# A change to a kernel

A Trainium2 kernel in raw Bass. Each change is traced through the code before it is run; then its result is given, and at the end why.

## The inputs

The reference program's inputs, by name, type and shape:

~~~text
x: float32 [2, 512, 512]
ctx_1024: float32 [2, 8192, 512]
L0_xattn_hW: float32 [512, 512]
L0_xattn_hb: float32 [512]
L0_xattn_cW: float32 [512, 512]
L0_xattn_cb: float32 [512]
L0_xattn_qW: float32 [512, 512]
L0_xattn_qb: float32 [512]
L0_xattn_kW: float32 [512, 512]
L0_xattn_kb: float32 [512]
L0_xattn_vW: float32 [512, 512]
L0_xattn_vb: float32 [512]
L0_xattn_oW: float32 [512, 512]
L0_xattn_ob: float32 [512]
L0_attn_A_log: float32 [512, 16]
L0_attn_B_param: float32 [512, 16]
L0_attn_C_param: float32 [512, 16]
L0_attn_log_dt: float32 [512]
L0_attn_in_w: float32 [1024, 512]
L0_attn_in_b: float32 [1024]
L0_attn_out_w: float32 [512, 512]
L0_attn_out_b: float32 [512]
L0_attn_ln_g: float32 [512]
L0_attn_ln_b: float32 [512]
L0_ffn_gate_w: float32 [512, 8]
L0_ffn_gate_b: float32 [8]
L0_ffn_expert_w: float32 [8, 512, 512]
L0_ffn_expert_b: float32 [8, 512]
~~~

## The kernel

This version passes the check below. Parts that the changes do not touch are left out, as marked.

~~~python
from contextlib import ExitStack
import concourse.bass as bass
from concourse import mybir
F32 = mybir.dt.float32
F32R = mybir.dt.float32r
I32 = mybir.dt.int32
ALU = mybir.AluOpType
ACT = mybir.ActivationFunctionType
AX_X = mybir.AxisListType.X
P = 128
B, S, D = 2, 512, 512
T = D // P
L = 8192
BLOCKS = L // P - T
CH = 512
NCH = L // CH
NS = 16
E = 8
UN = 8
STEPS = NCH * T
TRIPS = STEPS // UN
SCANS = NS * T
# ... lines 23 to 25 left out
SCALE = float(D) ** -0.5
LOWEST = -3.0e38
PASSES = ((0, 0), (0, 1), (1, 0))
EXPM1_DOUBLINGS = 8
RSQRT_SEED = float(0x5F3759DF)
# ... lines 31 to 52 stand in the diff
ROUNDED_KINDS = ("xT0", "xT1", "qWT", "x_to_q", "kWT", "q_to_ctx", "qc0", "vWT", "ctx_to_v", "oWT", "ctx_to_x",
                 "pooledT", "inT0", "inT1", "outT", "ffnT", "normT", "ctx0T")
ROUND = {name: k for k, name in enumerate(n for n in JOBS if n.split(".")[0] in ROUNDED_KINDS)}
# ... lines 56 to 62 stand in the diff
LOADS += [("out_w@0", 0)]
for _b in range(B):
    LOADS += [(f"W{_e}@{_b}", _e % 2) for _e in range(E)] + [("out_w@1", 0)] * (_b == 0)
BUF, LANDED = {}, {}
# ... lines 67 to 70 left out
def build(nc, x, ctx_in, hW, hb, cW, cb, qW, qb, kW, kb, vW, vb, oW, ob, A_log, B_param, C_param, log_dt,
          in_w, in_b, out_w, out_b, ln_g, ln_b, gate_w, gate_b, expert_w, expert_b, out):
    with ExitStack() as ctx:
        def sb(name, shape, dt=F32):
            return ctx.enter_context(nc.sbuf_tensor(name, shape, dt))
        def sem(name):
            return ctx.enter_context(nc.semaphore(name))
        hlA, hlB, hlC, hlD, hlE, hlF = (sb(f"hl_{n}", [P, 2, T, D], F32R) for n in "ABCDEF")
# ... lines 79 to 81 left out
        ctx_to_x = hlE
        weights_hl = [hlA, hlB]
        vbias_hl = sb("vbias_hl", [P, 2, T], F32R)
        kbias_hl = sb("kbias_hl", [P, 2, T, 2], F32R)
        probsT = [sb(f"probsT{n}", [P, 2, T, P], F32R) for n in range(2)]
        stage = [sb(f"stage{n}", [P, T, D]) for n in range(2)]
        probs = [sb(f"probs{n}", [P, CH]) for n in range(2)]
        rows = sb("rows", [P, T, D])
        qc1 = sb("qc1", [P, T, S])
        xb = sb("xb", [P, B, T, D])
        uT = sb("uT", [P, T, S])
# ... lines 93 to 106 stand in the diff
        gate_hl = sb("gate_hl", [P, 2, T, E], F32R)
        gbB = sb("gbB", [P, E])
        desc = sb("desc", [P, E])
        logit = sb("logit", [P, T, E])
        pick = sb("pick", [P, T, E])
# ... lines 112 to 132 left out
        ssm_w = sb("ssm_w", [P, 4, T, NS])
        dtv = sb("dtv", [P, T])
        abar = sb("abar", [P, NS, T])
# ... lines 136 to 142 stand in the diff
        stored = sem("stored")
        ident_zero, ident_ready, desc_ready = sem("ident_zero"), sem("ident_ready"), sem("desc_ready")
        filled, rounded, evacuated = sem("filled"), sem("rounded"), sem("evacuated")
        split_hi, split_done = sem("split_hi"), sem("split_done")
        gated, kept_hi, kept_split = sem("gated"), sem("kept_hi"), sem("kept_split")
        rows_ready = sem("rows_ready")
        link_done = sem("link_done")
        vectors_ready, ssm_exp, gate_ready, kbias_ready = (sem(n) for n in (
            "vectors_ready", "ssm_exp", "gate_ready", "kbias_ready"))
        vbias_ready, bias_row_ready = sem("vbias_ready"), sem("bias_row_ready")
        x_biased, resid_ready, resid_biased = sem("x_biased"), sem("resid_ready"), sem("resid_biased")
        z_gated, y_zeroed, onehot_ready = sem("z_gated"), sem("y_zeroed"), sem("onehot_ready")
        sums_zeroed, inbias_ready, in_lnb = sem("sums_zeroed"), sem("inbias_ready"), sem("in_lnb")
        scores_ready, stat_done, max_ready, dmax_ready, probs_ready, alpha_ready = (sem(n) for n in (
# ... lines 157 to 160 left out
        pv_ready, sums_updated = sem("pv_ready"), sem("sums_updated")
        scanned, scaled, summed = sem("scanned"), sem("scaled"), sem("summed")
        odd_scanned, odd_summed = sem("odd_scanned"), sem("odd_summed")
        block = ctx.enter_context(nc.Block())
        def matrix(w):
            return w.rearrange("(t p) n -> p t n", p=P)
# ... lines 167 to 170 left out
        def wait_pos(eng, s, base, value):
            if not isinstance(value, int) or value > 0:
                eng.wait_ge(s, value + base)
# ... lines 174 to 176 left out
                body(t, False, False)
            body(n - 1, False, True)
        @block.sync
# ... lines 180 to 191 stand in the diff
                sp.wait_ge(filled, JOB[f"ctx0T.3@{b}"] + 1)
                for c in range(2, NCH):
                    if c > 2:
                        sp.wait_ge(cT_ready, blocks + T * (c - 2))
                    sp.wait_ge(nat_split, base + T * (c - 1))
                    load(f"chunk{c}@{b}", ctx_rows[b * NCH + c])
                for c in range(2):
                    sp.wait_ge(cT_ready, blocks + BLOCKS - T + T * c)
                    sp.wait_ge(nat_split, base + STEPS - T + T * c)
                    load(f"in{c}@{b}", matrix(in_w[c * D:(c + 1) * D]))
            def expert_loads(b):
                sp.wait_ge(filled, JOB[f"outT.3@{b}"] + 1)
# ... lines 204 to 242 left out
        def _(pe):
            def open_bank(name):
                n = JOB[name]
                if n >= NBANK:
                    pe.wait_ge(evacuated, n - NBANK + 1)
                return bank[BANK[n]]
            def product(dst, lhs, k, rhs):
                for t in range(T):
                    for a, c in PASSES:
                        last = nc.tensor.matmul(dst, lhs[:, a, t, k * P:(k + 1) * P], rhs[:, c, t, :],
                                                start=(t == 0 and (a, c) == PASSES[0]),
                                                stop=(t == T - 1 and (a, c) == PASSES[-1]))
                return last
# ... lines 256 to 259 left out
            def evacuated_from(name):
                pe.wait_ge(evacuated, JOB[name] + 1)
# ... lines 262 to 269 left out
            def row_transposes(name, src, first):
                for k in range(T):
                    pe.wait_ge(rows_ready, first + k // 2)
                    dst = open_bank(name.replace("#", str(k)))
                    for t in range(T):
                        last = nc.tensor.transpose(dst[:, t * P:(t + 1) * P], src[:, k, t * P:(t + 1) * P], ident[:])
                    last.then_inc(filled, 1)
            def products(name, lhs, rhs):
                for k in range(T):
                    job = name.replace("#", str(k))
                    product(open_bank(job)[:], lhs, k, rhs).then_inc(filled, 1)
            def prepare():
                pe.wait_ge(ident_ready, 1)
                pe.wait_ge(in_stage[0], LANDED["qW"])
                transposes("qWT.#", stage[0])
                pe.wait_ge(in_vec, 16 * 7)
                nc.tensor.transpose(open_bank("vectors")[:, 0:32], vrows[:], ident[0:32, 0:32]).then_inc(filled, 1)
                row_transposes("xT0.#", rows, ROWS["x0"])
                split_of("hW")
                evacuated_from("qWT.3")
                products("x_to_q.#", hlB, hlA)
                pe.wait_ge(in_k, 16)
# ... lines 292 to 298 stand in the diff
                products("q1.#", hlC, hlD)
                kept_split_of("q0")
                evacuated_from("q_to_ctx.3")
                products("qc0.#", hlB, hlA)
                pe.wait_ge(in_v, 16)
                transposes("vWT.#", yT)
# ... lines 305 to 320 stand in the diff
                evacuated_from("oWT.3")
                pe.wait_ge(vbias_ready, 1)
                dst = open_bank("x_bias")
                for t in range(T):
                    for a, c in PASSES:
# ... lines 326 to 328 left out
                last.then_inc(filled, 1)
                products("ctx_to_x.#", hlB, hlC)
                products("qo0.#", hlA, hlC)
                pe.wait_ge(in_stage[0], LANDED["chunk0@0"])
                transposes("ctx0T.#@0", stage[0])
                products("qo1.#", hlF, hlC)
            def attention(b, jobs_before):
                base, blocks = b * STEPS, b * BLOCKS
                load0 = [LANDED[f"chunk0@{b}"], LANDED[f"chunk1@{b}"]]
                def context_block(t, u):
                    par, dd = (u // T + 1) % 2, u % T
# ... lines 340 to 343 left out
                def scores(t, u):
                    par, q = u // T % 2, u % T
# ... lines 346 to 356 left out
                def weigh(t, u):
                    par = u // T % 2
# ... lines 359 to 370 left out
                def trip(t, first, last):
                    for u in range(UN):
# ... lines 373 to 375 left out
                        if first and u == 1:
                            pe.wait_ge(evacuated, jobs_before)
# ... lines 378 to 383 left out
                pe.wait_ge(evacuated, jobs_before - T)
                trips(pe, TRIPS, trip)
                turn_probs(TRIPS - 1, UN - 1)
                weigh(TRIPS - 1, UN - 2)
                pe.wait_ge(in_stage[0], LANDED[f"in0@{b}"])
                pe.wait_ge(cT_split, blocks + BLOCKS)
# ... lines 390 to 409 stand in the diff
                if b == 0:
# ... lines 411 to 427 stand in the diff
                dst = open_bank(f"onehotT@{b}")
                for k in range(T):
                    last = nc.tensor.transpose(dst[0:E, k * P:(k + 1) * P], onehot[:, k, :], ident[:])
                last.then_inc(filled, 1)
                evacuated_from(f"onehotT@{b}")
                for k in range(T):
                    dst = open_bank(f"expert_bias.{k}@{b}")
                    nc.tensor.matmul(dst[:], onehotT[:, k * P:(k + 1) * P], eb[:], start=True, stop=True).then_inc(filled, 1)
                job0, split0 = JOB[f"expert.0@{b}"], SPLIT[f"W0@{b}"]
                with pe.Fori(0, MTRIPS) as t:
                    for u in range(UN):
                        if u % T == 0:
                            pe.wait_ge(split_done, t * UN + (split0 + u + T))
                        pe.wait_ge(evacuated, t * UN + (job0 + u - NBANK + 1))
# ... lines 442 to 454 left out
        def _(act):
# ... lines 456 to 461 left out
            def round_rows(name, slot):
                for k in range(T):
                    job = name.replace("#", str(k))
                    act.wait_ge(filled, JOB[job] + 1)
                    nc.scalar.activation(slot[:, 0, :, k * P:(k + 1) * P],
                                         bank[BANK[JOB[job]]][:].rearrange("p (t q) -> p t q", t=T), ACT.Copy).then_inc(rounded, 1)
            def round_scaled(name, slot):
                for k in range(T):
                    job = name.replace("#", str(k))
                    act.wait_ge(filled, JOB[job] + 1)
                    nc.scalar.activation(slot[:, 0, k, :], bank[BANK[JOB[job]]][:], ACT.Copy,
                                         scale=vecs[:, 20 + k:21 + k]).then_inc(rounded, 1)
# ... lines 474 to 517 left out
            def attention(b, jobs_before, scan):
                base, blocks = b * STEPS, b * BLOCKS
                load0 = [LANDED[f"chunk0@{b}"], LANDED[f"chunk1@{b}"]]
                def natural(t, u):
                    g = u + 2
                    par, j = g // T % 2, g % T
# ... lines 524 to 527 left out
                def context_block(t, u):
                    par, dd = (u // T + 1) % 2, u % T
# ... lines 530 to 535 left out
                def exponentials(t, u):
# ... lines 537 to 539 left out
                    act.wait_ge(max_ready, t * UN + (base + u + 1))
                    nc.scalar.activation(probs[u % 2][:], sbank[u % 2][:], ACT.Exp, bias=nbias[:, q:q + 1], scale=SCALE,
                                         accum_out=rsum[:, q:q + 1]).then_inc(probs_ready, 1)
                    act.wait_ge(dmax_ready, t * UN + (base + u + 1))
                    nc.scalar.activation(alpha[:, q:q + 1], dmax[:, q:q + 1], ACT.Exp, scale=SCALE).then_inc(alpha_ready, 1)
                def trip(t, first, last):
                    for u in range(UN):
# ... lines 547 to 550 left out
                            turned_probs(*((t, u - 1) if u else (t - 1, UN - 1)))
                        if first and scan and u == T:
                            gates(0)
# ... lines 554 to 607 stand in the diff
            middle(0)
# ... lines 609 to 614 stand in the diff
            mix_experts(1, False)
        @block.vector
        def _(dve):
            links = [0]
            def link(ins):
                links[0] += 1
                ins.then_inc(link_done, 1)
                dve.wait_ge(link_done, links[0])
            def lo_job(name, slot, k):
                dve.wait_ge(rounded, ROUND[name] + 1)
                nc.vector.tensor_tensor(slot[:, 1, k, :], bank[BANK[JOB[name]]][:], slot[:, 0, k, :].bitcast(F32),
                                        ALU.subtract).then_inc(evacuated, 1)
            def lo_jobs(name, slot):
                for k in range(T):
                    lo_job(name.replace("#", str(k)), slot, k)
# ... lines 630 to 636 left out
            def lo_scaled(name, slot):
                for k in range(T):
                    job = name.replace("#", str(k))
                    dve.wait_ge(rounded, ROUND[job] + 1)
                    nc.vector.scalar_tensor_tensor(slot[:, 1, k, :], bank[BANK[JOB[job]]][:], vecs[:, 20 + k:21 + k],
                                                   slot[:, 0, k, :].bitcast(F32), ALU.mult, ALU.subtract).then_inc(evacuated, 1)
            def normalize(src, pair, dst, dst2=None):
                two = slice(2 * pair, 2 * pair + 2)
                norms = 1 if dst2 is None else 2
                for t in (2 * pair, 2 * pair + 1):
                    last = nc.vector.bn_stats(bnst[:, t, :], src[:, t, :])
                link(last)
                for t in (2 * pair, 2 * pair + 1):
                    last = nc.vector.bn_aggr(mv[:, t, :], bnst[:, t, :])
                link(last)
                link(nc.vector.tensor_scalar(var[:, 0, two], mv[:, two, 1], EPS, None, ALU.add))
                if norms == 2:
                    link(nc.vector.scalar_tensor_tensor(var[:, 1, two], var[:, 0, two], EPS, mv[:, two, 1], ALU.mult, ALU.add))
                v, r, a = (m[:, 0:norms, two] for m in (var, rstd, newton))
                link(nc.vector.tensor_scalar(seed[:, 0:norms, two], v.bitcast(I32), 1, None, ALU.logical_shift_right))
                link(nc.vector.tensor_scalar(r.bitcast(I32), seed[:, 0:norms, two], -1.0, RSQRT_SEED, ALU.mult, ALU.add))
                for _k in range(3):
                    link(nc.vector.tensor_tensor(a, r, r, ALU.mult))
                    link(nc.vector.scalar_tensor_tensor(a, a, -0.5, v, ALU.mult, ALU.mult))
                    link(nc.vector.scalar_tensor_tensor(r, a, 1.5, r, ALU.add, ALU.mult))
                for n, out_rows in ((0, dst),) if dst2 is None else ((1, dst2), (0, dst)):
                    for t in (2 * pair, 2 * pair + 1):
                        last = nc.vector.tensor_scalar(out_rows[:, t, :], src[:, t, :], mv[:, t, 0:1], rstd[:, n, t:t + 1],
                                                       ALU.subtract, ALU.mult)
                    if n == norms - 1:
                        last.then_inc(rows_ready, 1)
                return last
            def keep_and_split(name, make, src, slot):
                for k in range(T + 1):
                    if k < T:
                        make(k)
                    if k > 0:
                        dve.wait_ge(kept_hi, KEPT[name] + k)
                        nc.vector.tensor_tensor(slot[:, 1, k - 1, :], src[:, k - 1, :], slot[:, 0, k - 1, :].bitcast(F32),
                                                ALU.subtract).then_inc(kept_split, 1)
            def folded_bias(dst, w, v, own):
                for t in range(T):
                    link(nc.vector.tensor_tensor_reduce(h[0][:], w[:, t, :], v[:], 1.0, 0.0, ALU.mult, ALU.add,
                                                        dst[:, t:t + 1]))
                return nc.vector.tensor_tensor(dst, dst, vecs[:, own:own + T], ALU.add)
            def prepare():
                nc.vector.memset(desc[:], 1.0).then_inc(desc_ready, 1)
# ... lines 684 to 693 stand in the diff
                nc.vector.tensor_copy(dtv[:], vecs[:, 28:32]).then_inc(vectors_ready, 1)
# ... lines 695 to 704 stand in the diff
                dve.wait_ge(in_k, 16)
                link(folded_bias(kbias[:], uT, probs[1], 4))
                for c in range(2):
                    last = nc.vector.tensor_copy(kbias_hl[:, 0, :, c], kbias[:])
                link(last)
# ... lines 710 to 716 left out
                link(nc.vector.tensor_copy(vbias_hl[:, 0], vbias[:]))
                nc.vector.tensor_tensor(vbias_hl[:, 1], vbias[:], vbias_hl[:, 0].bitcast(F32), ALU.subtract).then_inc(vbias_ready, 1)
                lo_jobs("qc0.#", hlD)
                lo_jobs("vWT.#", hlC)
                small_parameters()
# ... lines 722 to 727 stand in the diff
                lo_jobs("ctx_to_v.#", hlB)
                lo_jobs("oWT.#", hlC)
                dve.wait_ge(filled, JOB["x_bias"] + 1)
                nc.vector.tensor_tensor(obB[:], bank[BANK[JOB["x_bias"]]][:], obB[:], ALU.add).then_inc(evacuated, 1)
                lo_jobs("ctx_to_x.#", ctx_to_x)
# ... lines 733 to 736 left out
                folded_bias(inbias[:, T:2 * T], yT, probs[0], 16).then_inc(inbias_ready, 1)
# ... lines 738 to 777 left out
            def attention(b, scan):
                base, blocks = b * STEPS, b * BLOCKS
                def maxima(t, u):
                    par, q = u // T % 2, u % T
                    col = slice(q, q + 1)
# ... lines 783 to 796 left out
                def context_block(t, u):
                    par, dd = (u // T + 1) % 2, u % T
# ... lines 799 to 801 left out
                def sums(t, u):
                    q = u % T
                    col = slice(q, q + 1)
# ... lines 805 to 823 left out
                dve.wait_ge(sums_zeroed, 3 * (b + 1))
                trips(dve, TRIPS, trip)
                turned_probs(TRIPS - 1, UN - 1)
# ... lines 827 to 836 stand in the diff
                else:
                    scan.then_inc(odd_scanned, 1)
                    dve.wait_ge(odd_scanned, n + (b * SCANS // 2 + 1))
                    weight = cbdt[:].rearrange("p n d -> p (n d)")[:, bass.ds(s, 1)]
                    nc.vector.scalar_tensor_tensor(yT[:, k % T, :], h[1][:], weight, yT[:, k % T, :],
                                                   ALU.mult, ALU.add).then_inc(odd_summed, 1)
            def pool_context(b):
                dve.wait_ge(sums_updated, 2 * (b + 1) * STEPS)
                link(nc.vector.reciprocal(lsum[:], lsum[:]))
                for pair in range(2):
                    for t in (2 * pair, 2 * pair + 1):
                        last = nc.vector.tensor_scalar(rows[:, t, :], rows[:, t, :], lsum[:, t:t + 1], None, ALU.mult)
# ... lines 849 to 871 stand in the diff
                    if name == "u" and b == 0:
# ... lines 873 to 878 stand in the diff
                dve.wait_ge(summed, (b + 1) * SCANS // 2)
                dve.wait_ge(odd_summed, (b + 1) * SCANS // 2)
                dve.wait_ge(z_gated, (b + 1) * T)
# ... lines 882 to 899 stand in the diff
                last.then_inc(evacuated, 1)
                dve.wait_ge(evacuated, JOB[name] + 1)
                link(nc.vector.tensor_reduce(lmax[:, 0], logit[:], AX_X, ALU.max))
                dve.wait_ge(desc_ready, E)
                for k in range(T):
                    last = nc.vector.scalar_tensor_tensor(pick[:, k, :], logit[:, k, :], lmax[:, 0, k:k + 1], desc[:],
                                                          ALU.is_equal, ALU.mult)
                link(last)
                link(nc.vector.tensor_reduce(lmax[:, 1], pick[:], AX_X, ALU.max))
                for k in range(T):
                    last = nc.vector.tensor_scalar(onehot[:, k, :], pick[:, k, :], lmax[:, 1, k:k + 1], None, ALU.is_equal)
                last.then_inc(onehot_ready, 1)
            def mix_experts(b, scan):
# ... lines 913 to 915 left out
                for k in range(T):
                    name = f"expert_bias.{k}@{b}"
                    dve.wait_ge(filled, JOB[name] + 1)
                    nc.vector.tensor_tensor(xb[:, b, k, :], bank[BANK[JOB[name]]][:], xb[:, b, k, :],
                                            ALU.add).then_inc(evacuated, 1)
                job0 = JOB[f"expert.0@{b}"]
                weight = onehot[:].rearrange("p t e -> p (t e)")
                def trip(t, first, last):
                    for u in range(UN):
                        k = u % T
                        dve.wait_ge(filled, t * UN + (job0 + u + 1))
                        dve.wait_ge(evacuated, t * UN + (job0 + u + 1 - T))
                        nc.vector.scalar_tensor_tensor(xb[:, b, k, :], bank[BANK[job0 + u]][:],
                                                       weight[:, bass.ds(t * 2 + (k * E + u // T), 1)], xb[:, b, k, :],
                                                       ALU.mult, ALU.add).then_inc(evacuated, 1)
                        if scan:
                            for v in range(2):
                                scan_state(1, t * (2 * UN) + (2 * u + v), 2 * u + v, t * UN + u, False)
# ... lines 934 to 946 stand in the diff
            project_out(1, hlC)
            gate(1)
            mix_experts(1, False)
        @block.gpsimd
        def _(pool):
            nc.gpsimd.memset(ident[:], 0.0).then_inc(ident_zero, 1)
# ... lines 953 to 955 left out
            def lo_tiles(name, src, slot):
                for k in range(T):
                    pool.wait_ge(split_hi, SPLIT[name] + k + 1)
                    nc.gpsimd.tensor_tensor(slot[:, 1, k, :], src[:, k, :], slot[:, 0, k, :].bitcast(F32),
                                            ALU.subtract).then_inc(split_done, 1)
            def add_state(b, k, n, first):
# ... lines 962 to 968 stand in the diff
                    par, j = (u + 2) // T % 2, (u + 2) % T
                    pool.wait_ge(nat_hi, t * UN + (base + u + 2 + 1))
                    nc.gpsimd.tensor_tensor(nat[par][:, 1, j, :], stage[par][:, j, :], nat[par][:, 0, j, :].bitcast(F32),
                                            ALU.subtract).then_inc(nat_split, 1)
# ... lines 973 to 978 left out
                for j in range(2):
                    pool.wait_ge(nat_hi, base + j + 1)
                    nc.gpsimd.tensor_tensor(nat[0][:, 1, j, :], stage[0][:, j, :], nat[0][:, 0, j, :].bitcast(F32),
                                            ALU.subtract).then_inc(nat_split, 1)
                trips(pool, TRIPS, trip)
# ... lines 984 to 992 stand in the diff
                else:
# ... lines 994 to 1018 stand in the diff
            pool.wait_ge(rows_ready, ROWS["x1"])
            pool.wait_ge(evacuated, JOB["x_bias"] + 1)
            for b in range(B):
# ... lines 1022 to 1024 left out
            clear_sums(0)
            attention(0, False)
            middle(0)
            clear_sums(1)
# ... lines 1029 to 1034 stand in the diff
        "L0_attn_B_param", "L0_attn_C_param", "L0_attn_log_dt", "L0_attn_in_w", "L0_attn_in_b", "L0_attn_out_w",
        "L0_attn_out_b", "L0_attn_ln_g", "L0_attn_ln_b", "L0_ffn_gate_w", "L0_ffn_gate_b", "L0_ffn_expert_w",
        "L0_ffn_expert_b"]
_OUTS = [((B, S, D), "float32")]
# ... lines 1039 to 1056 left out
~~~

## The check

Each version is built for the chip and then run in the instruction-level simulator with its race detector on. The run must end, and the outputs must be finite and agree with the reference within bounds. A version can fail by a data race, a semaphore race, a deadlock, NaN or inf, wrong values, a read of memory that it has not written, or a refusal by the build. The simulator fills memory that was never written with NaN and refuses most reads of bytes that still belong to an earlier tile.

## Change 1, to the kernel above

~~~diff
--- before.py
+++ after.py
@@ -31,22 +31,21 @@
 def tiles(*names):
     return [f"{n}.{k}" for n in names for k in range(T)]
 def mid_jobs(b):
-    names = [f"{n}@{b}" for n in tiles("inT0", "inT1")]
+    names = [f"{n}@{b}" for n in tiles("inT0", "pooledT", "inT1")]
     names += [f"{n}@0" for n in tiles("outT")] * b
-    names += [f"{n}@{b}" for n in tiles("pooledT")]
+    names += [f"{n}@{b}" for n in tiles("x_attn")]
     names += [f"{n}@0" for n in tiles("x_ssm")] * b
-    names += [f"{n}@{b}" for n in tiles("x_attn")]
-    names += [f"{n}@0" for n in tiles("ffnT") + ["logits"]] * b
     names += [f"{n}@{b}" for n in tiles("normT", "u")]
     names += [f"{n}@1" for n in tiles("ctx0T")] * (1 - b)
-    return names + [f"{n}@{b}" for n in tiles("z")]
+    names += [f"{n}@{b}" for n in tiles("z")]
+    return names + [f"{n}@0" for n in tiles("ffnT") + ["logits", "logit_columns"]] * b
 def expert_jobs(b):
     return [f"onehotT@{b}"] + [f"{n}@{b}" for n in tiles("expert_bias") + [f"expert.{n}" for n in range(E * T)]]
 PREP_JOBS = (tiles("qWT") + ["vectors"] + tiles("xT0", "x_to_q", "kWT", "q0", "xT1", "q_to_ctx", "q1", "qc0", "vWT", "qc1")
-             + ["key_bias"] + tiles("ctx_to_v", "oWT") + ["x_bias"] + tiles("ctx_to_x", "qo0", "ctx0T@0", "qo1"))
+             + ["key_row.0", "key_row.1", "key_bias"] + tiles("ctx_to_v", "oWT") + ["x_bias"] + tiles("ctx_to_x", "qo0", "ctx0T@0", "qo1"))
 PREP_JOBS = [n if "@" not in n else "ctx0T" + n[n.index("."):] + "@0" for n in PREP_JOBS]
 JOBS = (PREP_JOBS + mid_jobs(0) + mid_jobs(1) + expert_jobs(0)
-        + [f"{n}@1" for n in tiles("outT", "x_ssm", "ffnT") + ["logits"]] + expert_jobs(1))
+        + [f"{n}@1" for n in tiles("outT", "x_ssm", "ffnT") + ["logits", "logit_columns"]] + expert_jobs(1))
 JOB = {name: n for n, name in enumerate(JOBS)}
 AFTER = [JOB[f"inT0.0@{b}"] for b in range(B)]
 BANK = [(n - AFTER[int(n >= AFTER[1])] + 6) % NBANK for n in range(len(JOBS))]
@@ -56,7 +55,7 @@
 SPLITS = ["hW", "cW", "qc1"] + [f"W{e}@{b}" for b in range(B) for e in range(E)]
 SPLIT = {name: T * n for n, name in enumerate(SPLITS)}
 KEPT = {name: T * n for n, name in enumerate(["q0", "q1", "gated@0", "gated@1"])}
-ROWS = {name: 2 * n + 1 for n, name in enumerate(["x0", "x1", "pooled@0", "norm@0", "pooled@1", "ffn@0", "norm@1", "ffn@1"])}
+ROWS = {name: 2 * n + 1 for n, name in enumerate(["x0", "x1", "pooled@0", "norm@0", "pooled@1", "norm@1", "ffn@0", "ffn@1"])}
 LOADS = [("qW", 0), ("hW", 1), ("oW", 0)]
 for _b in range(B):
     LOADS += [(f"chunk{_c}@{_b}", _c % 2) for _c in range(NCH)] + [(f"in0@{_b}", 0), (f"in1@{_b}", 1)]
@@ -93,14 +92,16 @@
         zT = sb("zT", [P, T, S])
         yT = sb("yT", [P, T, S])
         h = [sb(f"h{n}", [P, S]) for n in range(2)]
-        resid = sb("resid", [P, T, D])
-        qT = [rows, resid]
-        ffn_rows = [qc1, rows]
+        even_h = [[h[0], h[0]], [h[0], probs[0]]]
+        resid0 = sb("resid0", [P, T, D])
+        resid = [resid0, qc1]
+        qT = [rows, resid0]
         ident = sb("ident", [P, P])
         obB = sb("obB", [P, D])
         outbB = sb("outbB", [P, D])
         eb = sb("eb", [E, D])
         onehotT = sb("onehotT", [E, T * P])
+        key_row = [h[1], onehotT]
         vrows = sb("vrows", [32, P])
         vecs = sb("vecs", [P, 32])
         gate_raw = sb("gate_raw", [P, T, E])
@@ -136,7 +137,7 @@
         cbdt = sb("cbdt", [P, NS, T])
         bank = [ctx.enter_context(nc.psum_tensor(f"bank{n}", [P, 512], F32)) for n in range(NBANK)]
         sbank, tbank, obank, cbank = bank[0:2], bank[2:4], bank[4:6], bank[6:8]
-        in_x = [sem(f"in_x{b}") for b in range(B)]
+        in_x0, in_x1 = [sem(f"in_x0_{n}") for n in range(2)], sem("in_x1")
         in_stage = [sem(f"in_stage{n}") for n in range(2)]
         in_k, in_c, in_v, in_vec, in_bias, in_ssm, in_small = (sem(n) for n in (
             "in_k", "in_c", "in_v", "in_vec", "in_bias", "in_ssm", "in_small"))
@@ -180,12 +181,15 @@
         def _(sp):
             def load(name, src):
                 sp.dma_start(stage[BUF[name]][:], src).then_inc(in_stage[BUF[name]], 16)
-            load("qW", matrix(qW))
+            for pair in range(2):
+                two = slice(2 * pair, 2 * pair + 2)
+                sp.dma_start(xb[:, 0, two], matrix(x[0])[:, two]).then_inc(in_x0[pair], 16)
+                if pair == 0:
+                    load("qW", matrix(qW))
             load("hW", matrix(hW))
-            sp.dma_start(xb[:, 0], matrix(x[0])).then_inc(in_x[0], 16)
             sp.dma_start(zT[:], matrix(cW)).then_inc(in_c, 16)
             sp.dma_start(uT[:], matrix(kW)).then_inc(in_k, 16)
-            sp.dma_start(xb[:, 1], matrix(x[1])).then_inc(in_x[1], 16)
+            sp.dma_start(xb[:, 1], matrix(x[1])).then_inc(in_x1, 16)
             sp.dma_start(yT[:], matrix(vW)).then_inc(in_v, 16)
             def attention_loads(b):
                 base, blocks = b * STEPS, b * BLOCKS
@@ -292,7 +296,7 @@
                 transposes("kWT.#", uT)
                 evacuated_from("x_to_q.3")
                 products("q0.#", hlC, hlD)
-                row_transposes("xT1.#", resid, ROWS["x1"])
+                row_transposes("xT1.#", resid0, ROWS["x1"])
                 split_of("cW")
                 products("q_to_ctx.#", hlF, hlE)
                 evacuated_from("xT1.3")
@@ -305,16 +309,21 @@
                 kept_split_of("q1")
                 products("qc1.#", hlB, hlF)
                 pe.wait_ge(kbias_ready, 1)
+                for n in range(B):
+                    dst = open_bank(f"key_row.{n}")
+                    for t in range(T):
+                        for a, c in PASSES:
+                            last = nc.tensor.matmul(dst[0:2, :], kbias_hl[:, a, t, :], (hlA, hlF)[n][:, c, t, :],
+                                                    start=(t == 0 and (a, c) == PASSES[0]),
+                                                    stop=(t == T - 1 and (a, c) == PASSES[-1]))
+                    last.then_inc(filled, 1)
+                evacuated_from("vWT.3")
+                evacuated_from("key_row.1")
                 dst = open_bank("key_bias")
                 for n in range(B * T):
-                    for t in range(T):
-                        for a, c in PASSES:
-                            last = nc.tensor.matmul(dst[:, 2 * n:2 * n + 2],
-                                                    (hlA, hlF)[n // T][:, a, t, n % T * P:(n % T + 1) * P], kbias_hl[:, c, t, :],
-                                                    start=(t == 0 and (a, c) == PASSES[0]),
-                                                    stop=(t == T - 1 and (a, c) == PASSES[-1]))
+                    last = nc.tensor.transpose(dst[:, 2 * n:2 * n + 2], key_row[n // T][0:2, n % T * P:(n % T + 1) * P],
+                                               ident[0:2, 0:2])
                 last.then_inc(filled, 1)
-                evacuated_from("vWT.3")
                 products("ctx_to_v.#", hlC, hlE)
                 pe.wait_ge(in_stage[0], LANDED["oW"])
                 transposes("oWT.#", stage[0])
@@ -390,20 +399,17 @@
                 pe.wait_ge(probs_ready, base + STEPS)
                 transposes(f"inT0.#@{b}", stage[0])
                 weigh(TRIPS - 1, UN - 1)
+            def middle(b):
+                row_transposes(f"pooledT.#@{b}", rows, ROWS[f"pooled@{b}"])
                 pe.wait_ge(in_stage[1], LANDED[f"in1@{b}"])
-                pe.wait_ge(sums_updated, 2 * (base + STEPS))
                 transposes(f"inT1.#@{b}", stage[1])
-            def middle(b):
                 if b == 1:
                     pe.wait_ge(in_stage[0], LANDED["out_w@0"])
                     transposes("outT.#@0", stage[0])
-                row_transposes(f"pooledT.#@{b}", rows, ROWS[f"pooled@{b}"])
-                if b == 1:
-                    project_out(0)
                 evacuated_from(f"pooledT.3@{b}")
                 products(f"x_attn.#@{b}", hlA, ctx_to_x)
                 if b == 1:
-                    gate_logits(0)
+                    project_out(0)
                 row_transposes(f"normT.#@{b}", rows, ROWS[f"norm@{b}"])
                 evacuated_from(f"normT.3@{b}")
                 products(f"u.#@{b}", hlB, hlF)
@@ -411,17 +417,27 @@
                     pe.wait_ge(in_stage[0], LANDED["chunk0@1"])
                     transposes("ctx0T.#@1", stage[0])
                 products(f"z.#@{b}", hlC, hlF)
+                if b == 1:
+                    gate_logits(0)
             def project_out(b):
                 kept_split_of(f"gated@{b}")
                 evacuated_from(f"outT.3@{b}")
                 products(f"x_ssm.#@{b}", hlD if b == 0 else hlC, hlF)
             def gate_logits(b):
-                row_transposes(f"ffnT.#@{b}", ffn_rows[b], ROWS[f"ffn@{b}"])
+                row_transposes(f"ffnT.#@{b}", rows, ROWS[f"ffn@{b}"])
                 evacuated_from(f"ffnT.3@{b}")
                 pe.wait_ge(gate_ready, 1)
                 dst = open_bank(f"logits@{b}")
-                for k in range(T):
-                    last = product(dst[:, k * E:(k + 1) * E], hlD, k, gate_hl)
+                for t in range(T):
+                    for a, c in PASSES:
+                        last = nc.tensor.matmul(dst[0:E, :], gate_hl[:, a, t, :], hlD[:, c, t, :],
+                                                start=(t == 0 and (a, c) == PASSES[0]),
+                                                stop=(t == T - 1 and (a, c) == PASSES[-1]))
+                last.then_inc(filled, 1)
+                evacuated_from(f"logits@{b}")
+                dst = open_bank(f"logit_columns@{b}")
+                for k in range(T):
+                    last = nc.tensor.transpose(dst[:, k * E:(k + 1) * E], onehotT[:, k * P:(k + 1) * P], ident[0:E, 0:E])
                 last.then_inc(filled, 1)
             def mix_experts(b):
                 pe.wait_ge(onehot_ready, b + 1)
@@ -554,54 +570,56 @@
                         if not (last and u + 2 >= UN):
                             natural(t, u)
                         if scan and u % 2 == 0:
-                            scale_state(0, t * UN + u, t * T + u // 2)
+                            scale_state(0, t * UN + u, t * T + u // 2, u // 2)
                 act.wait_ge(filled, jobs_before)
                 act.wait_ge(in_stage[0], load0[0])
                 for j in range(2):
                     nc.scalar.activation(nat[0][:, 0, j, :], stage[0][:, j, :], ACT.Copy).then_inc(nat_hi, 1)
                 trips(act, TRIPS, trip)
                 turned_probs(TRIPS - 1, UN - 1)
-            def scale_state(b, s, n):
+            def scale_state(b, s, n, k):
                 act.wait_ge(scanned, n + (b * SCANS // 2 + 1))
                 col = cbdt[:].rearrange("p n d -> p (n d)")[:, bass.ds(s, 1)]
-                nc.scalar.activation(h[0][:], h[0][:], ACT.Copy, scale=col).then_inc(scaled, 1)
+                nc.scalar.activation(even_h[b][k % 2][:], even_h[b][k % 2][:], ACT.Copy, scale=col).then_inc(scaled, 1)
             def middle(b):
                 round_scaled(f"inT0.#@{b}", hlB)
+                round_rows(f"pooledT.#@{b}", hlA)
                 round_scaled(f"inT1.#@{b}", hlC)
                 if b == 0:
                     act.wait_ge(scores_ready, STEPS)
-                    round_rows(f"pooledT.#@{b}", hlA)
                     round_tiles(qc1, qc_hl)
                 else:
                     round_jobs("outT.#@0", hlF)
-                    round_rows(f"pooledT.#@{b}", hlA)
                     round_kept(gated, 0 * T, yT, hlD)
-                    round_rows("ffnT.#@0", hlD)
                 round_rows(f"normT.#@{b}", hlF)
                 if b == 0:
                     round_jobs("ctx0T.#@1", ctxT[0])
                 else:
+                    first_weights(0)
                     gates(1)
+                    round_rows("ffnT.#@0", hlD)
             def gates(b):
                 for k in range(T):
                     act.wait_ge(evacuated, JOB[f"z.{k}@{b}"] + 1)
                     nc.scalar.activation(zT[:, k, :], zT[:, k, :], ACT.Silu).then_inc(z_gated, 1)
+            def weights(par, k, landed, used):
+                act.wait_ge(in_stage[par], landed)
+                act.wait_ge(filled, used)
+                nc.scalar.activation(weights_hl[par][:, 0, k, :], stage[par][:, k, :], ACT.Copy).then_inc(split_hi, 1)
+            def first_weights(b):
+                used = JOB["x_attn.3@1"] if b == 0 else JOB[f"expert.{E * T - T - 1}@0"]
+                for k in range(T):
+                    weights(0, k, LANDED[f"W0@{b}"], used + 1)
             def mix_experts(b, scan):
                 job0 = JOB[f"expert.0@{b}"]
                 loads = [LANDED[f"W0@{b}"], LANDED[f"W1@{b}"]]
-                def weights(par, k, landed, used):
-                    act.wait_ge(in_stage[par], landed)
-                    act.wait_ge(filled, used)
-                    nc.scalar.activation(weights_hl[par][:, 0, k, :], stage[par][:, k, :], ACT.Copy).then_inc(split_hi, 1)
                 def trip(t, first, last):
                     for u in range(UN):
                         if not (last and u >= T):
                             par = 1 - u // T
                             weights(par, u % T, (t + u // T) * 16 + loads[par], t * UN + (job0 + u // T * T))
                         if scan:
-                            scale_state(1, t * (2 * UN) + 2 * u, t * UN + u)
-                for k in range(T):
-                    weights(0, k, loads[0], JOB[f"x_attn.3@1"] + 1)
+                            scale_state(1, t * (2 * UN) + 2 * u, t * UN + u, u)
                 trips(act, MTRIPS, trip)
             prepare()
             attention(0, len(PREP_JOBS), False)
@@ -609,6 +627,7 @@
             attention(1, JOB["z.3@0"] + 1, True)
             middle(1)
             mix_experts(0, True)
+            first_weights(1)
             round_jobs("outT.#@1", hlF)
             round_kept(gated, 1 * T, yT, hlC)
             round_rows("ffnT.#@1", hlD)
@@ -684,10 +703,10 @@
                 for e in range(E - 1):
                     dve.wait_ge(desc_ready, e + 1)
                     nc.vector.memset(desc[:, e:e + 1], float(E - e)).then_inc(desc_ready, 1)
+                for pair in range(2):
+                    dve.wait_ge(in_x0[pair], 16)
+                    normalize(xb[:, 0], pair, rows)
                 lo_jobs("qWT.#", hlA)
-                dve.wait_ge(in_x[0], 16)
-                for pair in range(2):
-                    normalize(xb[:, 0], pair, rows)
                 dve.wait_ge(filled, JOB["vectors"] + 1)
                 nc.vector.tensor_copy(vecs[:], bank[BANK[JOB["vectors"]]][:, 0:32]).then_inc(evacuated, 1)
                 dve.wait_ge(evacuated, JOB["vectors"] + 1)
@@ -695,10 +714,10 @@
                 lo_rows("xT0.#", hlD)
                 dve.wait_ge(in_bias, 32)
                 link(folded_bias(qbias[:], stage[0], probs[0], 0))
-                dve.wait_ge(in_x[1], 16)
-                normalize(xb[:, 1], 0, resid)
+                dve.wait_ge(in_x1, 16)
+                normalize(xb[:, 1], 0, resid0)
                 lo_jobs("x_to_q.#", hlC)
-                normalize(xb[:, 1], 1, resid)
+                normalize(xb[:, 1], 1, resid0)
                 lo_jobs("kWT.#", hlF)
                 keep_and_split("q0", lambda k: queries(0, k), qT[0], hlA)
                 lo_rows("xT1.#", hlD)
@@ -722,6 +741,9 @@
                 for k in range(T):
                     dve.wait_ge(filled, JOB[f"qc1.{k}"] + 1)
                     nc.vector.tensor_copy(qc1[:, k, :], bank[BANK[JOB[f"qc1.{k}"]]][:]).then_inc(evacuated, 1)
+                for n in range(B):
+                    dve.wait_ge(filled, JOB[f"key_row.{n}"] + 1)
+                    nc.vector.tensor_copy(key_row[n][0:2, :], bank[BANK[JOB[f"key_row.{n}"]]][0:2, :]).then_inc(evacuated, 1)
                 dve.wait_ge(filled, JOB["key_bias"] + 1)
                 nc.vector.tensor_copy(kq[:], bank[BANK[JOB["key_bias"]]][:, 0:2 * B * T].rearrange("p (n c) -> p n c", c=2)[:, :, 0]
                                       ).then_inc(evacuated, 1)
@@ -827,10 +849,11 @@
                 sums(TRIPS - 1, UN - 2)
                 sums(TRIPS - 1, UN - 1)
             def scan_state(b, s, k, n, first):
+                dst = h[1] if k % 2 else even_h[b][k // 2 % 2]
                 if not first:
-                    dve.wait_ge(odd_summed if k % 2 else summed, n + b * SCANS // 2)
+                    dve.wait_ge(odd_summed if k % 2 else summed, n + (b * SCANS // 2 - (b if k % 2 == 0 else 0)))
                 col = abar[:].rearrange("p n d -> p (n d)")[:, bass.ds(s, 1)]
-                scan = nc.vector.tensor_tensor_scan(h[k % 2][:], col.to_broadcast([P, S]), uT[:, k % T, :], 0.0,
+                scan = nc.vector.tensor_tensor_scan(dst[:], col.to_broadcast([P, S]), uT[:, k % T, :], 0.0,
                                                     ALU.mult, ALU.add)
                 if k % 2 == 0:
                     scan.then_inc(scanned, 1)
@@ -849,23 +872,30 @@
                     last.then_inc(rows_ready, 1)
             def middle(b):
                 pool_context(b)
+                lo_scaled(f"inT0.#@{b}", hlB)
                 lo_rows(f"pooledT.#@{b}", hlA)
+                lo_scaled(f"inT1.#@{b}", hlC)
                 if b == 1:
-                    project_out(0, hlD)
+                    lo_jobs("outT.#@0", hlF)
                 for pair in range(2):
                     for k in (2 * pair, 2 * pair + 1):
                         add_to_x(f"x_attn.{k}@{b}", b, k)
                     dve.wait_ge(evacuated, JOB[f"x_attn.{2 * pair + 1}@{b}"] + 1)
-                    if b == 1 and pair == 0:
-                        dve.wait_ge(resid_biased, 1)
-                    last = normalize(xb[:, b], pair, resid, rows)
+                    last = normalize(xb[:, b], pair, resid[b], rows)
                 last.then_inc(resid_ready, 1)
                 if b == 1:
-                    gate(0)
+                    dve.wait_ge(resid_biased, 1)
+                    for k in range(T):
+                        project_tile(0, k)
                 lo_rows(f"normT.#@{b}", hlF)
                 for name, dst, own in (("u", uT, 0), ("z", zT, T)):
                     for k in range(T):
                         job = f"{name}.{k}@{b}"
+                        if b == 1:
+                            if name == "u":
+                                add_mixed(0, k)
+                            elif k % 2 == 0:
+                                normalize(xb[:, 0], k // 2, rows)
                         dve.wait_ge(filled, JOB[job] + 1)
                         nc.vector.tensor_scalar(dst[:, k, :], bank[BANK[JOB[job]]][:], inbias[:, own + k:own + k + 1], None,
                                                 ALU.add).then_inc(evacuated, 1)
@@ -873,6 +903,17 @@
                         lo_jobs("ctx0T.#@1", ctxT[0])
                 dve.wait_ge(evacuated, JOB[f"u.3@{b}"] + 1)
                 dve.wait_ge(y_zeroed, b + 1)
+                if b == 1:
+                    gate(0)
+            def project_tile(b, k):
+                name = f"x_ssm.{k}@{b}"
+                dve.wait_ge(filled, JOB[name] + 1)
+                nc.vector.tensor_tensor(resid[b][:, k, :], bank[BANK[JOB[name]]][:], resid[b][:, k, :],
+                                        ALU.add).then_inc(evacuated, 1)
+            def add_mixed(b, k):
+                dve.wait_ge(evacuated, JOB[f"x_ssm.{k}@{b}"] + 1)
+                link(nc.vector.tensor_scalar(resid[b][:, k, :], resid[b][:, k, :], 10.0, -10.0, ALU.min, ALU.max))
+                link(nc.vector.tensor_tensor(xb[:, b, k, :], xb[:, b, k, :], resid[b][:, k, :], ALU.add))
             def gated_tile(k):
                 nc.vector.tensor_tensor(yT[:, k, :], yT[:, k, :], zT[:, k, :], ALU.mult).then_inc(gated, 1)
             def project_out(b, slot):
@@ -882,18 +923,16 @@
                 keep_and_split(f"gated@{b}", gated_tile, yT, slot)
                 dve.wait_ge(resid_biased, b + 1)
                 for k in range(T):
-                    name = f"x_ssm.{k}@{b}"
-                    dve.wait_ge(filled, JOB[name] + 1)
-                    nc.vector.tensor_tensor(resid[:, k, :], bank[BANK[JOB[name]]][:], resid[:, k, :],
-                                            ALU.add).then_inc(evacuated, 1)
-                    dve.wait_ge(evacuated, JOB[name] + 1)
-                    link(nc.vector.tensor_scalar(resid[:, k, :], resid[:, k, :], 10.0, -10.0, ALU.min, ALU.max))
-                    link(nc.vector.tensor_tensor(xb[:, b, k, :], xb[:, b, k, :], resid[:, k, :], ALU.add))
+                    project_tile(b, k)
+                    add_mixed(b, k)
                     if k % 2:
-                        normalize(xb[:, b], k // 2, ffn_rows[b])
+                        normalize(xb[:, b], k // 2, rows)
             def gate(b):
                 lo_rows(f"ffnT.#@{b}", hlD)
                 name = f"logits@{b}"
+                dve.wait_ge(filled, JOB[name] + 1)
+                nc.vector.tensor_copy(onehotT[:], bank[BANK[JOB[name]]][0:E, :]).then_inc(evacuated, 1)
+                name = f"logit_columns@{b}"
                 dve.wait_ge(filled, JOB[name] + 1)
                 for k in range(T):
                     last = nc.vector.tensor_tensor(logit[:, k, :], bank[BANK[JOB[name]]][:, k * E:(k + 1) * E], gbB[:], ALU.add)
@@ -934,13 +973,8 @@
                 trips(dve, MTRIPS, trip)
             prepare()
             attention(0, False)
-            lo_scaled("inT0.#@0", hlB)
-            lo_scaled("inT1.#@0", hlC)
             middle(0)
             attention(1, True)
-            lo_scaled("inT0.#@1", hlB)
-            lo_scaled("inT1.#@1", hlC)
-            lo_jobs("outT.#@0", hlF)
             middle(1)
             mix_experts(0, True)
             lo_jobs("outT.#@1", hlF)
@@ -962,7 +996,7 @@
                 pool.wait_ge(scaled, n + (b * SCANS // 2 + 1))
                 if not first:
                     pool.wait_ge(summed, n + (b * SCANS // 2 - 1))
-                nc.gpsimd.tensor_tensor(yT[:, k % T, :], yT[:, k % T, :], h[0][:], ALU.add).then_inc(summed, 1)
+                nc.gpsimd.tensor_tensor(yT[:, k % T, :], yT[:, k % T, :], even_h[b][k // 2 % 2][:], ALU.add).then_inc(summed, 1)
             def attention(b, scan):
                 base = b * STEPS
                 def natural(t, u):
@@ -984,9 +1018,11 @@
             def middle(b):
                 if b == 0:
                     lo_tiles("qc1", qc1, qc_hl)
+                else:
+                    gate_output(0)
                 pool.wait_ge(resid_ready, b + 1)
                 for t in range(T):
-                    last = nc.gpsimd.tensor_tensor(resid[:, t, :], resid[:, t, :], outbB[:], ALU.add)
+                    last = nc.gpsimd.tensor_tensor(resid[b][:, t, :], resid[b][:, t, :], outbB[:], ALU.add)
                 last.then_inc(resid_biased, 1)
                 if b == 0:
                     pool.wait_ge(inbias_ready, 1)
@@ -994,25 +1030,38 @@
                     pool.wait_ge(kept_split, KEPT["gated@0"] + T)
                 nc.gpsimd.memset(yT[:], 0.0).then_inc(y_zeroed, 1)
                 pool.wait_ge(y_zeroed, b + 1)
+                if b == 1:
+                    first_weights(0)
+            def gate_output(b):
+                pool.wait_ge(summed, (b + 1) * SCANS // 2)
+                pool.wait_ge(odd_summed, (b + 1) * SCANS // 2)
+                pool.wait_ge(z_gated, (b + 1) * T)
+                for k in range(T):
+                    nc.gpsimd.tensor_tensor(yT[:, k, :], yT[:, k, :], zT[:, k, :], ALU.mult).then_inc(gated, 1)
+                for k in range(T):
+                    pool.wait_ge(kept_hi, KEPT[f"gated@{b}"] + k + 1)
+                    nc.gpsimd.tensor_tensor(hlD[:, 1, k, :], yT[:, k, :], hlD[:, 0, k, :].bitcast(F32),
+                                            ALU.subtract).then_inc(kept_split, 1)
             def clear_sums(b):
                 pool.wait_ge(filled, JOB["key_bias" if b == 0 else "normT.3@0"] + 1)
                 nc.gpsimd.memset(rows[:], 0.0).then_inc(sums_zeroed, 1)
                 nc.gpsimd.memset(lsum[:], 0.0).then_inc(sums_zeroed, 1)
                 nc.gpsimd.memset(mrun[:, 0], LOWEST).then_inc(sums_zeroed, 1)
+            def weights(par, k, count):
+                pool.wait_ge(split_hi, count)
+                nc.gpsimd.tensor_tensor(weights_hl[par][:, 1, k, :], stage[par][:, k, :],
+                                        weights_hl[par][:, 0, k, :].bitcast(F32), ALU.subtract).then_inc(split_done, 1)
+            def first_weights(b):
+                for k in range(T):
+                    weights(0, k, SPLIT[f"W0@{b}"] + k + 1)
             def mix_experts(b, scan):
                 split0 = SPLIT[f"W0@{b}"]
-                def weights(par, k, count):
-                    pool.wait_ge(split_hi, count)
-                    nc.gpsimd.tensor_tensor(weights_hl[par][:, 1, k, :], stage[par][:, k, :],
-                                            weights_hl[par][:, 0, k, :].bitcast(F32), ALU.subtract).then_inc(split_done, 1)
                 def trip(t, first, last):
                     for u in range(UN):
                         if not (last and u >= T):
                             weights(1 - u // T, u % T, t * UN + (split0 + T + u + 1))
                         if scan:
                             add_state(1, 2 * u, t * UN + u, first and 2 * u < T)
-                for k in range(T):
-                    weights(0, k, split0 + k + 1)
                 trips(pool, MTRIPS, trip)
             lo_tiles("hW", stage[1], hlB)
             lo_tiles("cW", zT, hlE)
@@ -1029,6 +1078,7 @@
             attention(1, True)
             middle(1)
             mix_experts(0, True)
+            first_weights(1)
             mix_experts(1, False)
 _INS = ["x", "ctx_1024", "L0_xattn_hW", "L0_xattn_hb", "L0_xattn_cW", "L0_xattn_cb", "L0_xattn_qW", "L0_xattn_qb",
         "L0_xattn_kW", "L0_xattn_kb", "L0_xattn_vW", "L0_xattn_vb", "L0_xattn_oW", "L0_xattn_ob", "L0_attn_A_log",
~~~

### Trace

1. Hunks in order.
- Job lists: pooledT moves between inT0 and inT1. In batch 1, x_attn precedes x_ssm, and ffnT, logits and logit_columns come last. key_row.0/1 are new. BANK, JOB and ROUND shift.
- ROWS: norm@1 precedes ffn@0.
- Buffers: even_h, resid = [resid0, qc1], key_row = [h[1], onehotT]; ffn_rows goes. Semaphores in_x0[0..1] and in_x1 replace in_x.
- SP: x[0] loads in two halves around qW.
- PE: key bias becomes two row products plus transposes; the middle is reordered; logits become an 8-row product plus transposes.
- ACT: scale_state takes k, first_weights is hoisted, rounding is reordered.
- DVE: first normalize is earlier, scan target changes, project_out splits into project_tile and add_mixed, gate copies through onehotT.
- Pool: gate_output(0), resid[b], first_weights.

2. Does DVE evacuate in job order? Middle(1) jobs are inT0, pooledT, inT1, outT, x_attn, x_ssm, normT, u, z, ffnT, logits, logit_columns. DVE runs `lo_scaled inT0`, `lo_rows pooledT`, `lo_scaled inT1`, `lo_jobs outT`, add_to_x, project_tile, `lo_rows normT`, u, z, then gate(0). Same order. In middle(0), ctx0T@1 sits between u and z in both lists. In prep, key_row follows qc1 and precedes key_bias in both.

3. ROUND against ACT: inT0, pooledT, inT1, outT, normT, ffnT in middle(1); batch 0 ends with ctx0T. ACT's sequence agrees. ROWS: DVE normalizes norm@1 before ffn@0, inside the z loop, so ffn@0 starts at 13 and its pairs give 13 and 14.

4. Banks. With A = AFTER[b], inT0 takes 6,7,0,1, pooledT takes 2,3,4,5, inT1 takes 6,7,0,1. Does dropping `pe.wait_ge(sums_updated, ...)` expose obank 4,5? pooledT first waits `rows_ready`, and pool_context increments it only after `dve.wait_ge(sums_updated, 2 * (b + 1) * STEPS)`. inT1.0 is job A+8 and waits evacuated A+1, the evacuation of inT0.0. mid_jobs(0) has 32 jobs, so z@0 occupies (28..31)+6 mod 8 = 2..5, leaving 0,1,6,7 for the start of attention(1), where `jobs_before - T` is awaited. The last four stay protected by the wait at u == 1.

5. Can pool_context before lo_scaled(inT0) deadlock? The last weigh is issued on PE after inT0; inT0.k needs only evacuated up to A-4, all prep or z@0 jobs. PE reaches weigh, the sums complete, and DVE proceeds.

6. Key rows. `kbias_hl[:, a, t, :]` is [128,2], moving operand [128,512], output [2,512] fp32: one bank. PASSES is symmetric in hi and lo, so the swapped operands give the same three terms. The copy goes to h[1] and to onehotT rows 0:2; PE waits `evacuated_from("key_row.1")` before the transposes [2,128] to [128,2] with ident[0:2,0:2]. The column pairs at 2n match the kq reader. The prep lines around vbias that are left out do not show whether h[1] is otherwise used.

7. Logits. hlD holds [d, token], gate_hl [d, 8]; output [8,512] fills one bank. `tensor_copy(onehotT[:], ...)` covers all eight rows. PE waits evacuated logits, transposes four [8,128] blocks to columns k*8. DVE waits filled logit_columns before reading. For b=1 the overwrite of onehotT comes after DVE waited filled for expert_bias@0, whose matmuls were the last readers.

8. Even state buffers, batch 1. Scan n = t*8+u writes even_h[1][u%2]; scale uses k = u, add uses k = 2u, so k//2%2 = u%2: same buffer. DVE waits summed >= n+31. For n=2 that is 33, meaning add 0 of batch 1 is done, which freed h[0]. n=9 waits 40, adds 0..7 done, the last use of probs[0]. n=31 waits 62, adds 0..29 done.
The suspicious case is n=0: it waits only 31, yet h[0] was read by batch 0's 32nd add. DVE earlier passed `dve.wait_ge(y_zeroed, b + 1)` with value 2, and Pool raised that after gate_output's `pool.wait_ge(summed, 32)`. That chain covers it. Batch 0 subtracts nothing and keeps one buffer. probs[0] at n=1 was last used by attention(1), which PE finished long before.

9. gate_output(0) on Pool. It reads yT after summed 32, odd_summed 32, z_gated 4. ACT's round_kept waits gated, Pool then waits kept_hi k+1 and writes hlD[:,1]. Does DVE overwrite zT with z@1 too early? DVE first waits filled x_ssm@0 in project_tile, and PE issued those after kept_split of all four tiles, after every multiplication. yT's memset follows `kept_split` at KEPT["gated@0"] + T.
The gated and kept_split counters now have increments from both Pool and DVE. DVE's batch 1 increments follow filled x_ssm@0 and y_zeroed 2, so earlier waits cannot be met by them.

10. resid. resid0 is biased by Pool in middle(0), resid_biased 1, awaited by DVE before project_tile(0,k). resid[1] is qc1: its readers are ACT round_tiles and Pool lo_tiles in middle(0), and Pool's y_zeroed 1 follows both, awaited by DVE before middle(1). Batch 1's bias is awaited by `resid_biased, b + 1` = 2.

11. rows. norm@1 is read by PE; lo_rows(normT) waits rounded, which waits filled, before normalize(xb[:,0]) at z k=0. add_mixed ran for all four tiles in the u loop, each linked, so xb[:,0] is complete.

12. hlD and hlF. hlF holds outT until x_ssm; normT's rounding waits filled normT, later on PE. ffnT's rounding waits filled past x_ssm. PE matmuls complete in program order, so these counts suffice.

13. first_weights(0) writes hlA after filled x_attn.3@1, its last reader. first_weights(1) waits expert.27@0: expert 6 covers jobs 24..27, the last use of hlA; expert 7 uses hlB. It runs before round_jobs(outT.@1). W0@1 needs filled outT.3@1, and outT.3@1 needs evacuated only up to four jobs before outT.0@1, expert.27@0. No ACT work after first_weights(1) is needed for that, so no cycle. The SP lines that issue the remaining loads are left out.

14. Middle(1) cycle check. Pool gate_output needs ACT round_kept, which needs outT filled. PE outT.0 needs evacuated A+5, pooledT.0. DVE supplies it without Pool. PE x_ssm needs Pool's kept_split, which needs no DVE result past the evacuation of pooledT.3. Pool then waits resid_ready 2, which DVE raises before waiting x_ssm. ACT's gates(1) needs only z evacuations. DVE reaches gate(0) after y_zeroed 2; PE's ffnT needs rows_ready already raised.

15. Opening. DVE normalizes x[0] per half after in_x0[pair] 16; each semaphore serves one DMA. PE transposes qWT and vectors meanwhile without needing DVE, and xT0 follows. Other users of in_x in left-out lines would be a name error; none is printed.

16. Weighing: all counts, orders and buffer lifetimes traced agree. The riskiest new access is the first batch 1 scan into h[0] with a wait of 31, closed by `dve.wait_ge(y_zeroed, b + 1)` behind Pool's `pool.wait_ge(summed, (b + 1) * SCANS // 2)`. The forecast is a pass; the remaining doubt lies in left-out lines and in an ordering missed across Pool and DVE.

Verdict before the run: it passes the check (chance of passing: 80 in 100).

### Result

The version passed the check.

## Why change 1 passed

A near version failed with a semaphore race:

~~~text
SemaphoreRace: DVE (I-5298) waits for semaphore $100 in_x0 >= 16, which can be met by SP (I-52) (incremented it to 16) and also by SP (I-54) (incremented it to 32): on hardware the wait may pass after either.
~~~

From that version to this one:

~~~diff
--- before.py
+++ after.py
@@ -138,5 +138,5 @@
         bank = [ctx.enter_context(nc.psum_tensor(f"bank{n}", [P, 512], F32)) for n in range(NBANK)]
         sbank, tbank, obank, cbank = bank[0:2], bank[2:4], bank[4:6], bank[6:8]
-        in_x = [sem(f"in_x{b}") for b in range(B)]
+        in_x0, in_x1 = [sem(f"in_x0_{n}") for n in range(2)], sem("in_x1")
         in_stage = [sem(f"in_stage{n}") for n in range(2)]
         in_k, in_c, in_v, in_vec, in_bias, in_ssm, in_small = (sem(n) for n in (
@@ -184,5 +184,5 @@
             for pair in range(2):
                 two = slice(2 * pair, 2 * pair + 2)
-                sp.dma_start(xb[:, 0, two], matrix(x[0])[:, two]).then_inc(in_x[0], 16)
+                sp.dma_start(xb[:, 0, two], matrix(x[0])[:, two]).then_inc(in_x0[pair], 16)
                 if pair == 0:
                     load("qW", matrix(qW))
@@ -190,5 +190,5 @@
             sp.dma_start(zT[:], matrix(cW)).then_inc(in_c, 16)
             sp.dma_start(uT[:], matrix(kW)).then_inc(in_k, 16)
-            sp.dma_start(xb[:, 1], matrix(x[1])).then_inc(in_x[1], 16)
+            sp.dma_start(xb[:, 1], matrix(x[1])).then_inc(in_x1, 16)
             sp.dma_start(yT[:], matrix(vW)).then_inc(in_v, 16)
             def attention_loads(b):
@@ -705,5 +705,5 @@
                     nc.vector.memset(desc[:, e:e + 1], float(E - e)).then_inc(desc_ready, 1)
                 for pair in range(2):
-                    dve.wait_ge(in_x[0], 16 * (pair + 1))
+                    dve.wait_ge(in_x0[pair], 16)
                     normalize(xb[:, 0], pair, rows)
                 lo_jobs("qWT.#", hlA)
@@ -715,5 +715,5 @@
                 dve.wait_ge(in_bias, 32)
                 link(folded_bias(qbias[:], stage[0], probs[0], 0))
-                dve.wait_ge(in_x[1], 16)
+                dve.wait_ge(in_x1, 16)
                 normalize(xb[:, 1], 0, resid0)
                 lo_jobs("x_to_q.#", hlC)
~~~

The place most easily broken by this change is the opening load. `x[0]` now arrives as two DMAs, and DVE starts on the first half while the second may be in flight. `.then_inc(in_x0[pair], 16)` with `dve.wait_ge(in_x0[pair], 16)` gives each half its own semaphore, so only that half's DMA can meet the wait.

The near version used `in_x[0]` for both and waited `16 * (pair + 1)`. Its message says the wait for 16 can be met by I-52 (to 16) and also by I-54 (to 32). The Trainium skill's DMA page gives the reason: the engines of one DMA finish independently, completion is not FIFO per issuing engine, and two DMAs in flight on one semaphore can fill each other's count. The wait for 16 could then pass with part of the first half not landed. The rule comes from the message and that page, which agree.

The reordered middle holds too. Job lists and consumer order agree. The first batch 1 scan into `h[0]`, which waits only for 31, is covered by `dve.wait_ge(y_zeroed, b + 1)`, raised after `gate_output` waited for `summed` 32.

On a chip. No chip run of this version is shown, and a pass in the simulator leaves that open.

The trace in hindsight. The forecast was right. Step 15 closed the point that the near version broke, "each semaphore serves one DMA", though it did not say why a shared count would fail. Step 8 closed the buffer risk with counts that recompute.

One number is false. Step 13 says "four jobs before outT.0@1, expert.27@0"; `expert.27@0` is five jobs before `outT.0@1`. The conclusion stands. Step 5 also names the wrong jobs for batch 1: a count of A-4 ends at `ctx0T.3@1`, job A-5, and the four evacuations that `inT0` waits for there are those of `ctx0T@1`, not of z@0. They come from `middle(0)`, before `pool_context(1)`, so that conclusion stands too.

Steps 6, 13 and 15 left something to omitted lines: other uses of `h[1]`, the remaining SP loads, and other users of `in_x`. The pass settles these for the simulator only.

To carry over. When one load is split into several DMAs so that work can start on the first part, check that each part in flight has its own semaphore, because a lower threshold on a shared count does not name which DMA has landed.
